# Graph aggregation layer and capacity-limited top-1 mixture-of-experts layer over 6250 nodes

A Trainium2 kernel in raw Bass, and a series of changes to it. Each change is traced through the code, then its result is given.

The main loops run 49 trips; each takes four quads of 512 edges, one block of 128 nodes and, from trip 8 on, one chunk of 128 rows for an expert. Pool gathers edge rows into `ring`, PE multiplies them by the selection tiles that DVE builds, and DVE adds the sums from `ps_q` into the node blocks of `acc`. For the node block, ACT and PE form the linear layer, DVE builds `row` and the routing, and Pool scatters `row` into `disp_d`; the chunk reads rows back from `disp_d` and passes through `up`, `hid_transposes` and `down`. Each engine issues its own fixed program, and semaphores counted by trip, visit or chunk order the engines against each other. Within DVE, `dve.drain()` separates dependent instructions, and `chains` interleaves independent step lists with one drain between rounds.

## The inputs

The reference program's inputs, by name, type and shape:

~~~text
x: float32 [6250, 256]
src: int32 [100000]
dst: int32 [100000]
L0_gnn_weight: float32 [512, 256]
L0_gnn_bias: float32 [256]
L0_ffn_gate_w: float32 [256, 8]
L0_ffn_gate_b: float32 [8]
L0_ffn_w1: float32 [8, 256, 1024]
L0_ffn_b1: float32 [8, 1024]
L0_ffn_w2: float32 [8, 1024, 256]
L0_ffn_b2: float32 [8, 256]
~~~

## The kernel

This version passes the check below. Parts that the changes do not touch are left out, as marked.

~~~python
import numpy as np
import concourse.bass as bass
from concourse import mybir
from contextlib import ExitStack
FP32 = mybir.dt.float32
BF16 = mybir.dt.bfloat16
I32 = mybir.dt.int32
I16 = mybir.dt.int16
ALU = mybir.AluOpType
ACT = mybir.ActivationFunctionType
AX = mybir.AxisListType.X
P = 128
N = 6250
D = 256
E_EDGES = 100000
NB = -(-N // P)
LAST = N - (NB - 1) * P
TQ = 4
QE = TQ * P
QH = 98
NQ = 2 * QH
QS = 4
FULLQ = E_EDGES // QE
TAIL = E_EDGES - FULLQ * QE
PAD_DST = 16383
NPART = 3
XG = 7
NG = NB // XG
EX = 8
F = 1024
JF = F // P
KD = D // P
CAP = -(-5 * N // (4 * EX))
CH = -(-CAP // P)
SLOTS = CH * P
ROW = 260
C_OFF, C_RSTD, C_GATE, C_NODE = D, D + 1, D + 2, D + 3
EPS = 1e-5
AW = D + 1
TRIPS = NQ // QS
C0 = EX
TABW = 2 * TRIPS + 6
NSLOTS = 2 * TRIPS + EX * CH + 6
RV = EX + 1
DISP_ROWS = EX * SLOTS + P
FAR = 1 << 20
def gnn_moe_layer(nc, x, src, dst, gnn_w, gnn_b, gate_w, gate_b, w1, b1, w2, b2, out):
    ds = bass.ds
    parts_d = nc.dram_tensor("parts_d", (N, NPART * D), BF16, kind="Internal").ap()
    disp_d = nc.dram_tensor("disp_d", (DISP_ROWS, ROW), FP32, kind="Internal").ap()
    ctx = ExitStack()
    with ctx:
        def sb(name, shape, dt):
            return ctx.enter_context(nc.sbuf_tensor(name, shape, dt))
        def pb(name, shape):
            return ctx.enter_context(nc.psum_tensor(name, shape, FP32))
        def sem(name):
            return ctx.enter_context(nc.semaphore(name))
# ... lines 59 to 110 left out
        def carve(flat, at, n):
            return flat[:, at:at + n]
        XW = XG * D
# ... lines 114 to 187 left out
        logit_ps = sem("logit_ps")
        logit_ready = sem("logit_ready")
        exp_ready = sem("exp_ready")
        hot_ready = sem("hot_ready")
        count_ps = sem("count_ps")
        row_ready = sem("row_ready")
        x1_out = sem("x1_out")
        disp_out = sem("disp_out")
# ... lines 196 to 198 left out
        ys_in = sem("ys_in")
        xc_ready = sem("xc_ready")
        xc_ps = sem("xc_ps")
        xct_ready = sem("xct_ready")
        hid_ps = sem("hid_ps")
        hid_ready = sem("hid_ready")
        hidt_ps = sem("hidt_ps")
        hidt_ready = sem("hidt_ready")
        y_ready = sem("y_ready")
        res_ready = sem("res_ready")
        res_out = sem("res_out")
        block = ctx.enter_context(nc.Block())
        def chunks(t):
            return t - (C0 - 1)
        @block.sync
        def _(sp):
            def load_x(g):
                blocks = XG if g < NG - 1 else XG - 1
                sp.dma_start(xin[g % 3][:, 0:blocks * D].rearrange("p (b d) -> p b d", d=D),
                             x[ds(g * (XG * P), blocks * P), :].rearrange("(b p) d -> p b d", p=P)
                             ).then_inc(xin_in[g % 3], 16)
                if g == NG - 1:
                    sp.dma_start(xin[g % 3][0:LAST, (XG - 1) * D:XG * D], x[(NB - 1) * P:N, :]
                                 ).then_inc(xin_in[g % 3], 16)
            def store_parts(g, s, blocks):
                sp.dma_start(parts_d[ds(g * (XG * P), blocks * P), :].rearrange("(b p) d -> p b d", p=P),
                             parts[s][:, 0:blocks * NPART * D].rearrange("p (b d) -> p b d", d=NPART * D)
                             ).then_inc(parts_out[s], 16)
# ... lines 227 to 260 left out
            def load_weights(e, half):
                if half == 0:
                    for k in range(KD):
                        sp.dma_start(w1_sb[:, k, ds(e * F, F)],
                                     w1[ds(e, 1), k * P:(k + 1) * P, :].rearrange("e p f -> p (e f)")
                                     ).then_inc(weights_in, 16)
                else:
                    for j in range(0, JF, 4):
                        sp.dma_start(w2_sb[:, j:j + 4, ds(e * D, D)],
                                     w2[ds(e, 1), j * P:(j + 4) * P, :].rearrange("e (j p) f -> p (e j) f", p=P)
                                     ).then_inc(weights_in, 16)
# ... lines 272 to 274 left out
            def next_block(t, known):
                if known is None:
                    sp.load([blk2], ntab[0:1, ds(t, 1)])
                    return sp.snap(sp.snap(blk2, min_val=0, max_val=NB - 2) * P)
                return known * P
            def load_node(t, known=None, rows=P):
                b = next_block(t, known)
                if not isinstance(t, int):
                    sp.wait_ge(xb_free, t)
                sp.dma_start(xb[0:rows, :], x[ds(b, rows), :]).then_inc(xb_in, 16)
            def load_xs(t):
                sp.sem_inc(sp_turn, 1)
                sp.load(code, ctab[0:1, ds(t, 1), :])
                sp.dma_start(xs[:, :], disp_d[ds(sp.snap(code[0], min_val=0, max_val=EX * SLOTS), P), :]
                             ).then_inc(xs_in, 16)
            def load_ys(t):
                sp.load(code, ctab[0:1, ds(t, 1), :])
                first = sp.snap(code[0], min_val=0, max_val=EX * SLOTS)
                e = sp.snap(code[1], min_val=0, max_val=EX - 1)
                if not isinstance(t, int):
                    sp.wait_ge(res_out, 16 * chunks(t))
                sp.dma_start(ys[:, :], disp_d[ds(first, P), :]).then_inc(ys_in, 16)
                sp.dma_start(b2_b[:, :], b2[ds(e, 1), :].to_broadcast((P, D))).then_inc(ys_in, 16)
            def trip(t, node=True, chunk=True, known=None, rows=P, next_known=None, next_rows=P, next_node=True,
                     weights=False):
                if weights:
                    load_weights(t, 0)
                if node:
                    if known is None:
                        sp.load([blk], ntab[0:1, ds(t, 1)])
                    b = sp.snap(sp.snap(blk, min_val=0, max_val=NB - 2) * P) if known is None else known * P
                    sp.wait_ge(x1_ready, t + 1)
                    sp.dma_start(out[ds(b, rows), :], row[0:rows, 0:D]).then_inc(x1_out, 16)
                    if next_node:
                        load_node(t + 1, next_known, next_rows)
                if weights:
                    load_weights(t, 1)
                if chunk:
                    sp.wait_ge(code_ready, chunks(t))
                    sp.wait_ge(xc_ready, chunks(t))
                    if node:
                        sp.sem_inc(sp_turn, 1)
                        sp.wait_ge(disp_out, 16 * t)
                        sp.wait_ge(x1_out, 16 * t)
                    load_xs(t + 1)
                    load_ys(t)
# ... lines 321 to 351 left out
        def _(pool):
# ... lines 353 to 387 left out
            AC = NB * AW // NG
# ... lines 389 to 402 left out
            def gather(t, k, half):
                free = pool.snap((t * QS + k) * TQ + 2 * half + 2)
                turn = pool.snap(t * QS + (k + 1))
                pool.wait_ge(idx_ready, turn)
                pool.wait_ge(ring_free, free)
                pool.sem_inc(pool_turn, 1)
                for j in (2 * half, 2 * half + 1):
                    pool.indirect_dma_start(
                        ring[:, (k % 2) * TQ + j, :], None, parts_d[:, :],
                        bass.IndirectOffsetOnAxis(ap=idx[:, k * TQ + j:k * TQ + j + 1], axis=0)
                    ).then_inc(gathered[(2 * k + half) % 4], 16)
            def dispatch(t, rows=P):
                pool.wait_ge(row_ready, t + 1)
                pool.sem_inc(pool_turn, 1)
                pool.indirect_dma_start(
                    disp_d[:, :], bass.IndirectOffsetOnAxis(ap=slot[0:rows, 0:1], axis=0), row[0:rows, :], None,
                    bounds_check=EX * SLOTS - 1, oob_is_err=False).then_inc(disp_out, 16)
            def results(t):
                pool.wait_ge(res_ready, chunks(t))
                pool.sem_inc(pool_turn, 1)
                pool.indirect_dma_start(
                    out[:, :], bass.IndirectOffsetOnAxis(ap=node_i[:, 0:1], axis=0), ys[:, 0:D], None,
                    bounds_check=N - 1, oob_is_err=False).then_inc(res_out, 16)
            def trip(t, quads=True, node=True, chunk=True):
                for k in range(QS):
                    for half in range(2):
                        if quads:
                            gather(t, k, half)
                    if k == 2 and node:
                        dispatch(t)
                    if k == 3 and chunk:
                        results(t)
# ... lines 435 to 456 left out
        def _(act):
            def rsqrt_start(to, of, tmp):
                act.activation(tmp, of, ACT.Ln)
                act.drain()
                return act.activation(to, tmp, ACT.Exp, scale=-0.5)
# ... lines 462 to 482 left out
            last, end, t_reg = (act.alloc_register(n) for n in ("last_node_slot", "chunk_end", "slot"))
            def prepare_node(t, known=None):
                if known is None:
                    act.load([blk], ntab[0:1, ds(t, 1)])
                    known = act.snap(blk, min_val=0, max_val=NB - 2)
                act.wait_ge(xb_in, 16 * (t + 1))
                act.wait_ge(deg_ready, t + 1)
                act.activation(cat[:, 0:D], xb[:, :], ACT.Identity, scale=rstd1[:, ds(known, 1)],
                               bias=off1[:, ds(known, 1)])
                act.activation(cat[:, D:2 * D], acc[:, ds(known * AW, D)], ACT.Identity, scale=sm[:, 21:22]
                               ).then_inc(cat_ready, 1)
            def prepare_chunk():
                act.activation(hid[:, 0:D], xs[:, 0:D], ACT.Identity, scale=xs[:, C_RSTD:C_RSTD + 1],
                               bias=xs[:, C_OFF:C_OFF + 1]).then_inc(xc_ready, 1)
            def trip(t, node=True, chunk=True, next_node=True, next_known=None):
                c = chunks(t)
                if node:
                    act.wait_ge(cat_ps, t + 1)
                    act.activation(cat_t[:, :, :], ps_a[:, :, :], ACT.Copy).then_inc(catt_ready, 1)
                if chunk:
                    act.wait_ge(xc_ps, c)
                    act.activation(xc_t, ps_t[:, 0:KD, :], ACT.Copy).then_inc(xct_ready, 1)
                    act.load(code, ctab[0:1, ds(t, 1), :])
                    e = act.snap(code[1], min_val=0, max_val=EX - 1)
                if node:
                    act.wait_ge(z_ready, t + 1)
                    act.activation(hid_t[:, KD:2 * KD, :], ps_a[:, 0:KD, :], ACT.Square,
                                   accum_out=sm[:, 0:1])
                    act.drain()
                    rsqrt_start(sm[:, 2:3], sm[:, 0:1], sm[:, 1:2]).then_inc(norm_ready, 1)
                if chunk:
                    for h in range(2):
                        act.wait_ge(hid_ps, 2 * c - 1 + h)
                        act.activation(hid[:, h * 512:(h + 1) * 512], ps_h[:, h * 512:(h + 1) * 512],
                                       ACT.Copy).then_inc(hid_ready, 1)
                if chunk:
                    for h in range(2):
                        act.wait_ge(hidt_ps, 2 * c - 1 + h)
                        for j in range(h * 4, h * 4 + 4):
                            done = act.activation(hid_t[:, j, :], ps_t[:, j, :], ACT.Relu,
                                                  bias=b1_t[:, ds(e * JF + j, 1)])
                        done.then_inc(hidt_ready, 1)
                if node:
                    act.wait_ge(var2_ready, t + 1)
                    rsqrt_start(sm[:, 12:13], sm[:, 10:11], sm[:, 11:12]).then_inc(ln2_ready, 1)
                if node:
                    act.wait_ge(stat2_ready, t + 1)
                    act.activation(cat[:, D:2 * D], row[:, 0:D], ACT.Identity, scale=row[:, C_RSTD:C_RSTD + 1],
                                   bias=row[:, C_OFF:C_OFF + 1]).then_inc(xl_ready, 1)
                if node:
                    act.wait_ge(xl_ps, t + 1)
                    act.activation(cat_t[:, 0:KD, :], ps_a[:, 0:KD, :], ACT.Copy).then_inc(xlt_ready, 1)
                    act.wait_ge(logit_ready, t + 2)
                    act.activation(g8[:, 1, :], g8[:, 0, :], ACT.Exp, bias=sm[:, 16:17],
                                   accum_out=sm[:, 17:18]).then_inc(exp_ready, 1)
                    if next_node:
                        prepare_node(t + 1, next_known)
                if chunk:
                    act.wait_ge(xs_in, 16 * (c + 1))
                    prepare_chunk()
            prepare_node(0)
            with act.Fori(0, C0) as t:
                trip(t, chunk=False)
            act.wait_ge(xs_in, 16)
            prepare_chunk()
            with act.Fori(C0, TRIPS) as t:
                trip(t)
            act.load([last], ends[0:1, 0:1])
            act.reg_mov(t_reg, TRIPS)
            with act.While(lambda: act.snap(t_reg) + 1 < act.snap(last)):
                trip(act.snap(t_reg, min_val=0, max_val=TABW - 2))
                act.reg_add(t_reg, t_reg, 1)
            trip(act.snap(t_reg, min_val=0, max_val=TABW - 2), next_known=NB - 1)
            act.reg_add(t_reg, t_reg, 1)
            trip(act.snap(t_reg, min_val=0, max_val=TABW - 1), next_node=False)
            act.reg_add(t_reg, t_reg, 1)
            act.wait_ge(ends_ready, 1)
            act.load([end], ends[0:1, 1:2])
            with act.While(lambda: act.snap(t_reg) < act.snap(end)):
                trip(act.snap(t_reg, min_val=0, max_val=NSLOTS - 1), node=False)
                act.reg_add(t_reg, t_reg, 1)
        @block.tensor
        def _(pe):
# ... lines 566 to 614 left out
            def quad(t, k, between):
                pe.reg_mov(b, regs[2 * k])
                with pe.While(lambda: pe.snap(b) < pe.snap(regs[2 * k + 1])):
                    pe.wait_ge(sel_ready, pe.snap(n) + 1)
                    pe.wait_ge(acc_done, pe.snap(n) + 2)
                    visit(t, k, (k + 1) % 2, False)
                    pe.reg_add(n, n, 1)
                    pe.reg_add(b, b, 1)
                pe.wait_ge(sel_ready, pe.snap(n) + 1)
                pe.wait_ge(acc_done, pe.snap(n) + 1)
                visit(t, k, k % 2, True, between)
                pe.reg_add(n, n, 1)
            def trip(t, quads=True, node=True, chunk=True, alone=False):
                c = chunks(t)
                if chunk and not alone:
                    pe.load(code, ctab[0:1, ds(t, 1), :])
                    e = pe.snap(code[1], min_val=0, max_val=EX - 1)
                def cat_transposes():
                    pe.wait_ge(cat_ready, t + 1)
                    pe.wait_ge(logit_ready, t + 1)
                    for k in range(2 * KD):
                        last_ = pe.transpose(ps_a[:, k, :], cat[:, k * P:(k + 1) * P], ident[:, :])
                    last_.then_inc(cat_ps, 1)
                def xc_transposes():
                    pe.wait_ge(xc_ready, c)
                    for k in range(KD):
                        last_ = pe.transpose(ps_t[:, k, :], hid[:, k * P:(k + 1) * P], ident[:, :])
                    last_.then_inc(xc_ps, 1)
                def linear(h):
                    if h == 0:
                        pe.wait_ge(catt_ready, t + 1)
                    for k in (2 * h, 2 * h + 1):
                        last_ = pe.matmul(ps_a[:, 0:KD, :], cat_t[:, k, :], gw_sb[:, k, :],
                                          start=(k == 0), stop=(k == 2 * KD - 1))
                    if h == 1:
                        last_.then_inc(z_ready, 1)
                def up(h):
                    if h == 0:
                        if node:
                            pe.wait_ge(row_ready, t + 1)
                        pe.wait_ge(xct_ready, c)
                    for k in range(KD):
                        last_ = pe.matmul(ps_h[:, h * 512:(h + 1) * 512], xc_t[:, k, :],
                                          w1_sb[:, k, ds(e * F + h * 512, 512)],
                                          start=(k == 0), stop=(k == KD - 1))
                    last_.then_inc(hid_ps, 1)
                def hid_transposes(h):
                    pe.wait_ge(hid_ready, 2 * c - 1 + h)
                    for j in range(h * 4, h * 4 + 4):
                        last_ = pe.transpose(ps_t[:, j, :], hid[:, j * P:(j + 1) * P], ident[:, :])
                    last_.then_inc(hidt_ps, 1)
                def down(js):
                    for j in js:
                        if j == 0:
                            pe.wait_ge(res_ready, c)
                        if j % 4 == 0:
                            pe.wait_ge(hidt_ready, 2 * c - 1 + j // 4)
                        last_ = pe.matmul(ps_b[:, 0:D], hid_t[:, j, :], w2_sb[:, j, ds(e * D, D)],
                                          start=(j == 0), stop=(j == JF - 1))
                    if js[-1] == JF - 1:
                        last_.then_inc(y_ready, 1)
                def xl_transposes():
                    pe.wait_ge(xl_ready, t + 1)
                    for k in range(KD):
                        last_ = pe.transpose(ps_a[:, k, :], cat[:, D + k * P:D + (k + 1) * P], ident[:, :])
                    last_.then_inc(xl_ps, 1)
                def gate():
                    pe.wait_ge(xlt_ready, t + 1)
                    for k in range(KD):
                        last_ = pe.matmul(ps_a[:, 3, 0:EX], cat_t[:, k, :], gatew_sb[:, k, :],
                                          start=(k == 0), stop=(k == KD - 1))
                    last_.then_inc(logit_ps, 1)
                def counts(rows=P):
                    pe.wait_ge(hot_ready, t + 1)
                    pe.matmul(ps_h[:, 0:EX], tri[0:rows, :], hot[0:rows, :], start=True, stop=True)
                    pe.matmul(ps_h[:, EX:2 * EX], ones[0:rows, :], hot[0:rows, :],
                              start=True, stop=True).then_inc(count_ps, 1)
                if alone:
                    return counts(LAST)
                def steps(*parts_):
                    def run():
                        for on, f, *args in parts_:
                            if on:
                                f(*args)
                    return run
                plan = [[steps(), steps((node, cat_transposes), (chunk, xc_transposes)), steps((node, counts)),
                         steps((node, linear, 0), (node, linear, 1))],
                        [steps((chunk, up, 0)), steps((chunk, up, 1)), steps(), steps()],
                        [steps((chunk, hid_transposes, 0)), steps((chunk, hid_transposes, 1)), steps(),
                         steps((chunk, down, (0, 1)))],
                        [steps((chunk, down, (2, 3))), steps((chunk, down, (4, 5))), steps((chunk, down, (6, 7))),
                         steps((node, xl_transposes), (node, gate))]]
                for k in range(QS):
                    if quads:
                        quad(t, k, plan[k])
                    else:
                        for step in plan[k]:
                            step()
                if quads:
                    pe.load(regs, qtab[0:1, ds(t * QS + QS, QS), :])
            pe.load(regs, qtab[0:1, 0:QS, :])
            with pe.Fori(0, C0) as t:
                trip(t, chunk=False)
            pe.wait_ge(weights_in, 16 * EX * (KD + JF // 4))
            with pe.Fori(C0, TRIPS) as t:
                trip(t)
            pe.load([last], ends[0:1, 0:1])
            pe.reg_mov(t_reg, TRIPS)
            with pe.While(lambda: pe.snap(t_reg) < pe.snap(last)):
                trip(pe.snap(t_reg, min_val=0, max_val=TABW - 1), quads=False)
                pe.reg_add(t_reg, t_reg, 1)
            trip(pe.snap(t_reg, min_val=0, max_val=TABW - 1), quads=False)
# ... lines 727 to 734 left out
        def _(dve):
            def newton(to, v, r, tmp):
                dve.tensor_tensor(tmp, v, r, ALU.mult)
                dve.drain()
                dve.tensor_tensor(tmp, tmp, r, ALU.mult)
                dve.drain()
                dve.tensor_scalar(tmp, tmp, -0.5, 1.5, ALU.mult, ALU.add)
                dve.drain()
                return dve.tensor_tensor(to, tmp, r, ALU.mult)
            def half_newton(v, r, to):
                dve.scalar_tensor_tensor(out=to, in0=v, scalar=r, in1=r, op0=ALU.mult, op1=ALU.mult)
                dve.drain()
                return dve.tensor_scalar(to, to, -0.5, 1.5, ALU.mult, ALU.add)
            dve.sem_inc(acc_done, 1)
            def edge_lists():
# ... lines 750 to 776 left out
                dve.tensor_copy(qtab[0:1, 0:NQ, :].rearrange("o q m -> o m q"),
                                ps_b[0:1, 0:4 * QH].rearrange("o (m q) -> o m q", m=2)).then_inc(qtab_ready, 1)
            def slot_tables():
                count, ta, tb, tc = tabs
# ... lines 781 to 806 left out
                dve.memset(other[:, 0:1], 0.0)
                dve.tensor_tensor(other[:, 1:TABW], cur[:, 0:TABW - 1], count[:, 0:TABW - 1], ALU.add)
                dve.drain()
                dve.tensor_copy(ntab[:, :], other[:, 0:TABW])
                dve.tensor_scalar(last_f[:, :], other[:, TRIPS + 1:TRIPS + 2], -1.0, float(TRIPS + NB), ALU.mult, ALU.add)
                dve.tensor_tensor(tc[:, 0:TABW - 1], other[:, 1:TABW], other[:, 0:TABW - 1], ALU.subtract)
                dve.memset(tc[:, TABW - 1:TABW], 0.0)
                dve.drain().then_inc(vrow, 1)
                dve.tensor_copy(ends[:, 0:1], last_f[:, :]).then_inc(qtab_ready, 1)
                dve.wait_ge(valid_ps, 1)
                dve.tensor_copy(valid[:, :], ps_b[:, 0:TABW])
                dve.drain().then_inc(valid_ready, 1)
                dve.memset(ps_b[:, 0:D], 0.0)
                dve.memset(ps_h[:, 0:2 * EX], 0.0)
            def stats(g):
                s = g % 2
                dve.wait_ge(xin_in[g % 3], 16 * (g // 3 + (1 if g < NG - 1 else 2)))
                x_g = xin[g % 3][:, :].rearrange("p (b d) -> p b d", d=D)
                o = s * 2 * XG
                for b in range(XG):
                    dve.bn_stats(bn1[:, b * 6:(b + 1) * 6], x_g[:, b, :])
                dve.drain()
                for b in range(XG):
                    dve.bn_aggr(mv1[:, o + 2 * b:o + 2 * b + 2], bn1[:, b * 6:(b + 1) * 6])
                dve.drain()
                dve.tensor_scalar(mv1[:, o + 1:o + 2 * XG:2], mv1[:, o + 1:o + 2 * XG:2], EPS, None,
                                  ALU.add).then_inc(var1_ready, 1)
            stats(0)
            for g in range(NG):
# ... lines 836 to 864 left out
            def quad_rows(q, k):
                dve.tensor_copy(dst_q[:, k, :], dst_t[:, ds(q, 1), :])
                dve.tensor_copy(idx[:, k * TQ:(k + 1) * TQ], src_t[:, ds(q, 1), :]).then_inc(idx_ready, 1)
            def select(k, s, b):
                dve.scalar_tensor_tensor(
                    out=sel[:, s, :, :], in0=lane[:, :].rearrange("p (j m) -> p j m", j=1).to_broadcast((P, TQ, P)),
                    scalar=block0[:, ds(b, 1)],
                    in1=dst_q[:, k, :].rearrange("p (j m) -> p j m", m=1).to_broadcast((P, TQ, P)),
                    op0=ALU.add, op1=ALU.is_equal).then_inc(sel_ready, 1)
            def add(s, b):
                to = acc[:, ds(b * AW, AW)]
                dve.tensor_tensor(to, to, ps_q[s][:, 0:AW], ALU.add).then_inc(acc_done, 1)
            n = dve.alloc_register("visits")
            b = dve.alloc_register("visit_block")
            pending = dve.alloc_register("pending_block")
            regs = [dve.alloc_register(f"quad_blocks{i}") for i in range(2 * QS)]
            dve.reg_mov(n, 0)
            dve.reg_mov(pending, 0)
            for q in range(3):
                quad_rows(q, q)
            dve.drain()
            blk = dve.alloc_register("node_block")
            last, end, t_reg = (dve.alloc_register(m) for m in ("last_node_slot", "chunk_end", "slot"))
            def select_quad(k):
                dve.reg_mov(b, regs[2 * k])
                with dve.While(lambda: dve.snap(b) < dve.snap(regs[2 * k + 1])):
                    to = dve.snap(b, min_val=0, max_val=NB - 1)
                    dve.drain()
                    dve.wait_ge(visit_done, dve.snap(n) + 2)
                    select(k, (k + 1) % 2, to)
                    add((k + 1) % 2, dve.snap(pending, min_val=0, max_val=NB - 1))
                    dve.reg_mov(pending, b)
                    dve.reg_add(n, n, 1)
                    dve.reg_add(b, b, 1)
                to = dve.snap(b, min_val=0, max_val=NB - 1)
                dve.drain()
                dve.wait_ge(visit_done, dve.snap(n) + 1)
                select(k, k % 2, to)
            def add_last(t, k):
                dve.wait_ge(visit_done, dve.snap(n) + 2)
                add((k + 1) % 2, dve.snap(pending, min_val=0, max_val=NB - 1))
                dve.reg_mov(pending, b)
                dve.reg_add(n, n, 1)
                quad_rows(t * QS + k + 3, (k + 3) % QS)
            def block_of(t, known):
                if known is None:
                    dve.load([blk], ntab[0:1, ds(t, 1)])
                    return dve.snap(blk, min_val=0, max_val=NB - 2)
                return known
            def prepare_node(t, known=None):
                c = block_of(t, known)
                dve.tensor_copy(sm[:, 26:27], node_id[:, ds(c, 1)])
                dve.tensor_scalar(sm[:, 21:22], acc[:, ds(c * AW + D, 1)], 1.0, None, ALU.max)
                dve.drain()
                dve.reciprocal(sm[:, 21:22], sm[:, 21:22]).then_inc(deg_ready, 1)
            def chains(*steps):
                steps = [list(c) for c in steps if c]
                for r in range(max(len(c) for c in steps)):
                    if r:
                        dve.drain()
                    for c in steps:
                        if r < len(c):
                            c[r]()
            def finish_row(t):
                def s0():
                    dve.wait_ge(count_ps, t + 1)
                    dve.tensor_tensor(g8[:, 6, :], ps_h[:, 0:EX], seen[:, :], ALU.add)
                    dve.tensor_scalar(sm[:, 24:25], sm[:, 19:20], float(-SLOTS), float((EX + RV) * SLOTS - 1),
                                      ALU.mult, ALU.add)
                def s1():
                    dve.tensor_tensor(g8[:, 6, :], g8[:, 6, :], hot[:, :], ALU.mult)
                    dve.tensor_tensor(seen[:, :], ps_h[:, EX:2 * EX], seen[:, :], ALU.add)
                def s2():
                    dve.tensor_reduce(sm[:, 22:23], g8[:, 6, :], AX, ALU.max)
                def s3():
                    dve.tensor_scalar(sm[:, 23:24], sm[:, 22:23], float(CAP), float(EX * SLOTS), ALU.is_gt, ALU.mult)
                    dve.tensor_tensor(sm[:, 24:25], sm[:, 22:23], sm[:, 24:25], ALU.add)
                def s4():
                    dve.tensor_tensor(slot[:, :], sm[:, 23:24], sm[:, 24:25], ALU.add).then_inc(row_ready, 1)
                return [s0, s1, s2, s3, s4]
            def new_row(t):
                dve.wait_ge(norm_ready, t + 1)
                half_newton(sm[:, 0:1], sm[:, 2:3], sm[:, 3:4])
                dve.drain()
                dve.tensor_tensor(sm[:, 4:5], sm[:, 3:4], sm[:, 2:3], ALU.mult)
                dve.drain()
                dve.wait_ge(x1_out, 16 * (t + 1))
                dve.wait_ge(disp_out, 16 * (t + 1))
                dve.scalar_tensor_tensor(out=row[:, 0:D], in0=ps_a[:, 0:KD, :].rearrange("p k d -> p (k d)"), scalar=sm[:, 4:5], in1=xb[:, :],
                                         op0=ALU.mult, op1=ALU.add)
                dve.drain().then_inc(xb_free, 1)
                dve.tensor_tensor(row[:, 0:D], row[:, 0:D], gb_sb[:, :], ALU.add).then_inc(x1_ready, 1)
                dve.drain()
                dve.bn_stats(bn[:, :], row[:, 0:D])
                dve.drain()
                dve.bn_aggr(sm[:, 8:10], bn[:, :])
                dve.drain()
                dve.tensor_scalar(sm[:, 10:11], sm[:, 9:10], EPS, None, ALU.add).then_inc(var2_ready, 1)
                dve.tensor_copy(row[:, C_NODE:C_NODE + 1], sm[:, 26:27])
            def normalise_row(t):
                dve.wait_ge(ln2_ready, t + 1)
                half_newton(sm[:, 10:11], sm[:, 12:13], sm[:, 13:14])
                dve.tensor_scalar(sm[:, 14:15], sm[:, 8:9], sm[:, 12:13], -1.0, ALU.mult, ALU.mult)
                dve.drain()
                dve.tensor_tensor(row[:, C_RSTD:C_RSTD + 1], sm[:, 13:14], sm[:, 12:13], ALU.mult)
                dve.tensor_tensor(row[:, C_OFF:C_OFF + 1], sm[:, 13:14], sm[:, 14:15], ALU.mult)
                dve.drain().then_inc(stat2_ready, 1)
            def route(t):
                def s0():
                    dve.wait_ge(logit_ps, t + 1)
                    dve.tensor_tensor(g8[:, 0, :], ps_a[:, 3, 0:EX], gateb_sb[:, :], ALU.add)
                def s1():
                    dve.tensor_reduce(sm[:, 16:17], g8[:, 0, :], AX, ALU.max, negate=True).then_inc(logit_ready, 1)
                def s2():
                    dve.wait_ge(exp_ready, t + 1)
                    dve.reciprocal(sm[:, 18:19], sm[:, 17:18])
                def s3():
                    dve.tensor_scalar(g8[:, 2, :], g8[:, 1, :], sm[:, 18:19], None, ALU.mult)
                def s4():
                    dve.tensor_reduce(row[:, C_GATE:C_GATE + 1], g8[:, 2, :], AX, ALU.max)
                def s5():
                    dve.scalar_tensor_tensor(out=g8[:, 3, :], in0=g8[:, 2, :], scalar=row[:, C_GATE:C_GATE + 1],
                                             in1=rev9[:, :], op0=ALU.is_equal, op1=ALU.mult)
                def s6():
                    dve.tensor_reduce(sm[:, 25:26], g8[:, 3, :], AX, ALU.max)
                def s7():
                    dve.tensor_scalar(sm[:, 19:20], sm[:, 25:26], valid[:, ds(t, 1)], None, ALU.mult)
                def s8():
                    dve.tensor_scalar(hot[:, :], rev9[:, :], sm[:, 19:20], None, ALU.is_equal).then_inc(hot_ready, 1)
                return [s0, s1, s2, s3, s4, s5, s6, s7, s8]
            def choose(t, whole=True):
                lim, least = (float((CAP // P) * P), float(P)) if whole else (float(CAP), 1.0)
                have, cand, hit, take = (g8[0:1, r, :] for r in (4, 5, 4, 7))
                def s0():
                    dve.scalar_tensor_tensor(out=have, in0=seen[0:1, :], scalar=lim, in1=taken[:, :],
                                             op0=ALU.min, op1=ALU.subtract)
                def s1():
                    dve.scalar_tensor_tensor(out=cand, in0=have, scalar=least, in1=rev[0:1, :],
                                             op0=ALU.is_ge, op1=ALU.mult)
                def s2():
                    dve.tensor_reduce(sm[0:1, 27:28], cand, AX, ALU.max)
                def s3():
                    dve.tensor_scalar(hit, rev[0:1, :], sm[0:1, 27:28], None, ALU.is_equal)
                    dve.tensor_scalar(sm[0:1, 28:29], sm[0:1, 27:28], 1.0, -1.0, ALU.max, ALU.mult)
                def s4():
                    dve.tensor_tensor(take, hit, taken[:, :], ALU.mult)
                    dve.tensor_scalar(ctab[0:1, ds(t + 2, 1), 1], sm[0:1, 28:29], float(EX), None, ALU.add)
                def s5():
                    dve.tensor_reduce(sm[0:1, 29:30], take, AX, ALU.max)
                    dve.scalar_tensor_tensor(out=taken[:, :], in0=hit, scalar=float(P), in1=taken[:, :],
                                             op0=ALU.mult, op1=ALU.add)
                def s6():
                    dve.scalar_tensor_tensor(out=sm[0:1, 30:31], in0=sm[0:1, 27:28], scalar=float(-SLOTS),
                                             in1=sm[0:1, 29:30], op0=ALU.mult, op1=ALU.add)
                def s7():
                    dve.tensor_scalar(ctab[0:1, ds(t + 2, 1), 0], sm[0:1, 30:31], float(EX * SLOTS), None, ALU.add)
                def s8():
                    dve.sem_inc(code_ready, 1)
                return [s0, s1, s2, s3, s4, s5, s6, s7, s8]
            def result(t, node):
                c = chunks(t)
                y, keep, lim = b2_b, cat[:, 0:D], cat[:, D:2 * D]
                def s0():
                    if node:
                        dve.wait_ge(cat_ps, t + 1)
                    dve.wait_ge(y_ready, c)
                    dve.wait_ge(ys_in, 32 * c)
                    dve.tensor_tensor(y[:, :], ps_b[:, 0:D], b2_b[:, :], ALU.add)
                def s1():
                    dve.tensor_scalar(y[:, :], y[:, :], ys[:, C_GATE:C_GATE + 1], None, ALU.mult)
                def s2():
                    dve.tensor_scalar(lim, y[:, :], -1e4, 1e4, ALU.max, ALU.min)
                    dve.tensor_tensor(keep, y[:, :], y[:, :], ALU.is_equal)
                def s3():
                    dve.tensor_tensor(lim, lim, keep, ALU.mult)
                def s4():
                    dve.tensor_scalar(keep.bitcast(I32), y[:, :], 0.0, 0.0, ALU.mult, ALU.is_equal)
                def s5():
                    dve.copy_predicated(lim, keep.bitcast(I32), y[:, :])
                    dve.tensor_copy(node_i[:, :], ys[:, C_NODE:C_NODE + 1])
                def s6():
                    dve.tensor_tensor(ys[:, 0:D], lim, ys[:, 0:D], ALU.add)
                def s7():
                    dve.sem_inc(res_ready, 1)
                return [s0, s1, s2, s3, s4, s5, s6, s7]
            def trip(t, quads=True, node=True, chunk=True, known=None, next_node=True, next_known=None):
                if quads:
                    dve.wait_ge(cat_ready, t + 1)
                    add_last(t, 0)
                    select_quad(1)
                chains(finish_row(t) if node else [], result(t, node) if chunk else [])
                if quads:
                    add_last(t, 1)
                    select_quad(2)
                if quads:
                    add_last(t, 2)
                    select_quad(3)
                if node:
                    new_row(t)
                    normalise_row(t)
                if quads:
                    add_last(t, 3)
                    dve.load(regs, qtab[0:1, ds(t * QS + QS, QS), :])
                    select_quad(0)
                if node and next_node:
                    prepare_node(t + 1, next_known)
                chains(route(t) if node else [], choose(t, whole=node) if chunk and next_node else [])
            dve.sem_inc(hot_ready, 1)
            dve.sem_inc(logit_ready, 1)
            dve.sem_inc(code_ready, 1)
            dve.wait_ge(const_in, 16 * 4)
            prepare_node(0)
            dve.wait_ge(cat_ready, 1)
            dve.load(regs, qtab[0:1, 0:QS, :])
            select_quad(0)
            with dve.Fori(0, C0) as t:
                trip(t, chunk=False)
            with dve.Fori(C0, TRIPS) as t:
                trip(t)
            dve.drain()
            dve.wait_ge(visit_done, dve.snap(n) + 2)
            add((NQ - 1) % 2, dve.snap(pending, min_val=0, max_val=NB - 1))
            dve.drain()
            dve.load([last], ends[0:1, 0:1])
            dve.reg_mov(t_reg, TRIPS)
            with dve.While(lambda: dve.snap(t_reg) + 1 < dve.snap(last)):
                trip(dve.snap(t_reg, min_val=TRIPS, max_val=TABW - 4), quads=False)
                dve.reg_add(t_reg, t_reg, 1)
            trip(dve.snap(t_reg, min_val=TRIPS, max_val=TABW - 4), quads=False, next_known=NB - 1)
# ... lines 1094 to 1122 left out
_INS = ["x", "src", "dst", "L0_gnn_weight", "L0_gnn_bias", "L0_ffn_gate_w", "L0_ffn_gate_b",
        "L0_ffn_w1", "L0_ffn_b1", "L0_ffn_w2", "L0_ffn_b2"]
def kernel(**inputs):
# ... lines 1126 to 1129 left out
    for name in _INS:
        a = np.ascontiguousarray(inputs[name])
        arrays[f"in_{name}"] = a
        args.append(nc.dram_tensor(f"in_{name}", a.shape, mybir.dt.from_np(a.dtype), kind="ExternalInput").ap())
    args.append(nc.dram_tensor("out_0", (N, D), FP32, kind="ExternalOutput").ap())
# ... lines 1135 to 1138 left out
~~~

## The check

Each version is built for the chip and then run in the instruction-level simulator with its race detector on. The run must end, and the outputs must be finite and agree with the reference within bounds. A version can fail by a data race (a PSUM bank conflict among them), a semaphore race, a deadlock, NaN or inf, wrong values, a read of memory that it has not written, or a refusal by the build. The simulator fills memory that was never written with NaN and refuses most reads of bytes that still belong to an earlier tile.

## Change 1, to the kernel above

~~~diff
--- before.py
+++ after.py
@@ -697,9 +697,9 @@
                             if on:
                                 f(*args)
                     return run
-                plan = [[steps(), steps((node, cat_transposes), (chunk, xc_transposes)), steps((node, counts)),
+                plan = [[steps(), steps((node, cat_transposes), (chunk, xc_transposes)), steps(),
                          steps((node, linear, 0), (node, linear, 1))],
-                        [steps((chunk, up, 0)), steps((chunk, up, 1)), steps(), steps()],
+                        [steps((node, counts), (chunk, up, 0)), steps((chunk, up, 1)), steps(), steps()],
                         [steps((chunk, hid_transposes, 0)), steps((chunk, hid_transposes, 1)), steps(),
                          steps((chunk, down, (0, 1)))],
                         [steps((chunk, down, (2, 3))), steps((chunk, down, (4, 5))), steps((chunk, down, (6, 7))),
@@ -817,7 +817,6 @@
                 dve.tensor_copy(valid[:, :], ps_b[:, 0:TABW])
                 dve.drain().then_inc(valid_ready, 1)
                 dve.memset(ps_b[:, 0:D], 0.0)
-                dve.memset(ps_h[:, 0:2 * EX], 0.0)
             def stats(g):
                 s = g % 2
                 dve.wait_ge(xin_in[g % 3], 16 * (g // 3 + (1 if g < NG - 1 else 2)))
~~~

The change moves `counts` from the third step of the first quad's plan to just ahead of `up(0)` in the second quad's plan, and drops the memset of `ps_h[:, 0:2 * EX]`. Two things are to be checked: whether `count_ps` and `row_ready` can each still be reached when `counts` runs directly before `up(0)`, and whether every read of `ps_h[:, 0:2 * EX]` follows a matmul that wrote it.

On DVE, `select_quad(1)` issues its closing `select(k, k % 2, to)` before the `chains` call in which `finish_row` waits for `count_ps` at t + 1. PE enters quad 1's closing visit on `sel_ready` and `acc_done` at n + 1, and the selects and adds that raise them lie ahead of that wait. `counts` needs `hot_ready` at t + 1: the starting 1 plus t earlier calls of `route`. Between the old place and the new one PE passes `linear`, which waits for ACT's `catt_ready`, and quad 1's loop visits, whose selects and adds also lie ahead of that wait; Pool issues quad 1's gathers ahead of its `dispatch(t)`. So `count_ps` arrives, `s4` raises `row_ready`, and `up(0)`, next on PE, proceeds.

`finish_row` reads `ps_h[:, 0:EX]` in `s0` and `ps_h[:, EX:2 * EX]` in `s1`, both behind that wait. The two matmuls of `counts` write exactly these 16 columns with `start=True`, and the second carries the increment; the Trainium skill's TensorE page has matmuls complete in program order. ACT's copies of `ps_h` wait for `hid_ps`, after `up` has written all 512 columns of the half. No read depends on the dropped zeros.

Verdict: it passes the check.

Result: the version passed the check.

## Change 2, on top of change 1

~~~diff
--- before.py
+++ after.py
@@ -205,6 +205,7 @@
         hidt_ps = sem("hidt_ps")
         hidt_ready = sem("hidt_ready")
         y_ready = sem("y_ready")
+        y_read = sem("y_read")
         res_ready = sem("res_ready")
         res_out = sem("res_out")
         block = ctx.enter_context(nc.Block())
@@ -532,14 +533,15 @@
                 if node:
                     act.wait_ge(xl_ps, t + 1)
                     act.activation(cat_t[:, 0:KD, :], ps_a[:, 0:KD, :], ACT.Copy).then_inc(xlt_ready, 1)
-                    act.wait_ge(logit_ready, t + 2)
-                    act.activation(g8[:, 1, :], g8[:, 0, :], ACT.Exp, bias=sm[:, 16:17],
-                                   accum_out=sm[:, 17:18]).then_inc(exp_ready, 1)
                     if next_node:
                         prepare_node(t + 1, next_known)
                 if chunk:
                     act.wait_ge(xs_in, 16 * (c + 1))
                     prepare_chunk()
+                if node:
+                    act.wait_ge(logit_ready, t + 2)
+                    act.activation(g8[:, 1, :], g8[:, 0, :], ACT.Exp, bias=sm[:, 16:17],
+                                   accum_out=sm[:, 17:18]).then_inc(exp_ready, 1)
             prepare_node(0)
             with act.Fori(0, C0) as t:
                 trip(t, chunk=False)
@@ -650,8 +652,6 @@
                         last_.then_inc(z_ready, 1)
                 def up(h):
                     if h == 0:
-                        if node:
-                            pe.wait_ge(row_ready, t + 1)
                         pe.wait_ge(xct_ready, c)
                     for k in range(KD):
                         last_ = pe.matmul(ps_h[:, h * 512:(h + 1) * 512], xc_t[:, k, :],
@@ -666,7 +666,9 @@
                 def down(js):
                     for j in js:
                         if j == 0:
-                            pe.wait_ge(res_ready, c)
+                            pe.wait_ge(y_read, c)
+                            if node:
+                                pe.wait_ge(row_ready, t + 1)
                         if j % 4 == 0:
                             pe.wait_ge(hidt_ready, 2 * c - 1 + j // 4)
                         last_ = pe.matmul(ps_b[:, 0:D], hid_t[:, j, :], w2_sb[:, j, ds(e * D, D)],
@@ -686,8 +688,10 @@
                     last_.then_inc(logit_ps, 1)
                 def counts(rows=P):
                     pe.wait_ge(hot_ready, t + 1)
-                    pe.matmul(ps_h[:, 0:EX], tri[0:rows, :], hot[0:rows, :], start=True, stop=True)
-                    pe.matmul(ps_h[:, EX:2 * EX], ones[0:rows, :], hot[0:rows, :],
+                    if chunk:
+                        pe.wait_ge(y_read, c)
+                    pe.matmul(ps_b[:, D:D + EX], tri[0:rows, :], hot[0:rows, :], start=True, stop=True)
+                    pe.matmul(ps_b[:, D + EX:D + 2 * EX], ones[0:rows, :], hot[0:rows, :],
                               start=True, stop=True).then_inc(count_ps, 1)
                 if alone:
                     return counts(LAST)
@@ -924,15 +928,17 @@
                     for c in steps:
                         if r < len(c):
                             c[r]()
+            def nothing():
+                pass
             def finish_row(t):
                 def s0():
                     dve.wait_ge(count_ps, t + 1)
-                    dve.tensor_tensor(g8[:, 6, :], ps_h[:, 0:EX], seen[:, :], ALU.add)
+                    dve.tensor_tensor(g8[:, 6, :], ps_b[:, D:D + EX], seen[:, :], ALU.add)
                     dve.tensor_scalar(sm[:, 24:25], sm[:, 19:20], float(-SLOTS), float((EX + RV) * SLOTS - 1),
                                       ALU.mult, ALU.add)
                 def s1():
                     dve.tensor_tensor(g8[:, 6, :], g8[:, 6, :], hot[:, :], ALU.mult)
-                    dve.tensor_tensor(seen[:, :], ps_h[:, EX:2 * EX], seen[:, :], ALU.add)
+                    dve.tensor_tensor(seen[:, :], ps_b[:, D + EX:D + 2 * EX], seen[:, :], ALU.add)
                 def s2():
                     dve.tensor_reduce(sm[:, 22:23], g8[:, 6, :], AX, ALU.max)
                 def s3():
@@ -1028,7 +1034,7 @@
                         dve.wait_ge(cat_ps, t + 1)
                     dve.wait_ge(y_ready, c)
                     dve.wait_ge(ys_in, 32 * c)
-                    dve.tensor_tensor(y[:, :], ps_b[:, 0:D], b2_b[:, :], ALU.add)
+                    dve.tensor_tensor(y[:, :], ps_b[:, 0:D], b2_b[:, :], ALU.add).then_inc(y_read, 1)
                 def s1():
                     dve.tensor_scalar(y[:, :], y[:, :], ys[:, C_GATE:C_GATE + 1], None, ALU.mult)
                 def s2():
@@ -1051,22 +1057,22 @@
                     dve.wait_ge(cat_ready, t + 1)
                     add_last(t, 0)
                     select_quad(1)
-                chains(finish_row(t) if node else [], result(t, node) if chunk else [])
+                chains(result(t, node) if chunk else [], ([nothing] if chunk else []) + finish_row(t) if node else [])
                 if quads:
                     add_last(t, 1)
                     select_quad(2)
                 if quads:
                     add_last(t, 2)
                     select_quad(3)
+                    dve.load(regs, qtab[0:1, ds(t * QS + QS, QS), :])
                 if node:
                     new_row(t)
+                    if next_node:
+                        prepare_node(t + 1, next_known)
                     normalise_row(t)
                 if quads:
                     add_last(t, 3)
-                    dve.load(regs, qtab[0:1, ds(t * QS + QS, QS), :])
                     select_quad(0)
-                if node and next_node:
-                    prepare_node(t + 1, next_known)
                 chains(route(t) if node else [], choose(t, whole=node) if chunk and next_node else [])
             dve.sem_inc(hot_ready, 1)
             dve.sem_inc(logit_ready, 1)
~~~

The change moves the counts to `ps_b`, adds `y_read`, runs ACT's Exp after its `prepare_node`, and calls DVE's `prepare_node` between `new_row` and `normalise_row`. Two things are to be checked: whether the copy into `row[:, C_NODE:C_NODE + 1]` is ordered before `prepare_node` rewrites `sm[:, 26:27]`, and whether the `acc` block `prepare_node` releases is complete and unwritten until ACT has read it.

`new_row` ends with `dve.tensor_scalar(sm[:, 10:11], sm[:, 9:10], EPS, None, ALU.add)` and `dve.tensor_copy(row[:, C_NODE:C_NODE + 1], sm[:, 26:27])`; its last `dve.drain()` stands before both. Next comes `prepare_node(t + 1, next_known)`, which loads a register and issues `dve.tensor_copy(sm[:, 26:27], node_id[:, ds(c, 1)])`. In the version it starts from, the drains of `normalise_row` lay between these copies. Now nothing does, so in trip 0 the column is rewritten with its read unsynchronised: a data race on `sm`. The Trainium skill's VectorE page measures stale data for a read straight after a write with no semaphore between them, and gives no measurement for a write behind a read in one queue, so what is certain is that this breaks the check's rule.

`prepare_node` also raises `deg_ready`, on which ACT reads `acc[:, ds(known * AW, D)]`. `add_last(t, 3)` and the loop adds of `select_quad(0)` follow it, while the wait on `cat_ready` that holds adds back stands at the next trip's top. That is a second, real fault, met later because those adds are issued after `prepare_node` and `normalise_row`.

Verdict: it fails with a data race.

Result: the version failed with a data race.

~~~text
RaceCondition: Single-core race (core 0)
WRITE(sm) without proper synchronization with prior op READ(sm) which is DVE instruction #295, but this WRITE is only synchronized with DVE instructions through #293.
Prior Instruction I-3721 : DVE TensorCopy out=[dt.float32@row_set+259:[[260, 128], [1, 1]]] in=[dt.float32@sm_set+26:[[32, 128], [1, 1]]] 
Current Instruction I-3729 : DVE TensorCopy out=[dt.float32@sm_set+26:[[32, 128], [1, 1]]] in=[dt.float32@node_id_set:R[DVE_tmp_3732][[49, 128], [1, 1]]] 
~~~

## Change 3, on top of change 1

~~~diff
--- before.py
+++ after.py
@@ -205,6 +205,7 @@
         hidt_ps = sem("hidt_ps")
         hidt_ready = sem("hidt_ready")
         y_ready = sem("y_ready")
+        y_read = sem("y_read")
         res_ready = sem("res_ready")
         res_out = sem("res_out")
         block = ctx.enter_context(nc.Block())
@@ -532,14 +533,15 @@
                 if node:
                     act.wait_ge(xl_ps, t + 1)
                     act.activation(cat_t[:, 0:KD, :], ps_a[:, 0:KD, :], ACT.Copy).then_inc(xlt_ready, 1)
-                    act.wait_ge(logit_ready, t + 2)
-                    act.activation(g8[:, 1, :], g8[:, 0, :], ACT.Exp, bias=sm[:, 16:17],
-                                   accum_out=sm[:, 17:18]).then_inc(exp_ready, 1)
                     if next_node:
                         prepare_node(t + 1, next_known)
                 if chunk:
                     act.wait_ge(xs_in, 16 * (c + 1))
                     prepare_chunk()
+                if node:
+                    act.wait_ge(logit_ready, t + 2)
+                    act.activation(g8[:, 1, :], g8[:, 0, :], ACT.Exp, bias=sm[:, 16:17],
+                                   accum_out=sm[:, 17:18]).then_inc(exp_ready, 1)
             prepare_node(0)
             with act.Fori(0, C0) as t:
                 trip(t, chunk=False)
@@ -650,8 +652,6 @@
                         last_.then_inc(z_ready, 1)
                 def up(h):
                     if h == 0:
-                        if node:
-                            pe.wait_ge(row_ready, t + 1)
                         pe.wait_ge(xct_ready, c)
                     for k in range(KD):
                         last_ = pe.matmul(ps_h[:, h * 512:(h + 1) * 512], xc_t[:, k, :],
@@ -666,7 +666,9 @@
                 def down(js):
                     for j in js:
                         if j == 0:
-                            pe.wait_ge(res_ready, c)
+                            pe.wait_ge(y_read, c)
+                            if node:
+                                pe.wait_ge(row_ready, t + 1)
                         if j % 4 == 0:
                             pe.wait_ge(hidt_ready, 2 * c - 1 + j // 4)
                         last_ = pe.matmul(ps_b[:, 0:D], hid_t[:, j, :], w2_sb[:, j, ds(e * D, D)],
@@ -686,8 +688,10 @@
                     last_.then_inc(logit_ps, 1)
                 def counts(rows=P):
                     pe.wait_ge(hot_ready, t + 1)
-                    pe.matmul(ps_h[:, 0:EX], tri[0:rows, :], hot[0:rows, :], start=True, stop=True)
-                    pe.matmul(ps_h[:, EX:2 * EX], ones[0:rows, :], hot[0:rows, :],
+                    if chunk:
+                        pe.wait_ge(y_read, c)
+                    pe.matmul(ps_b[:, D:D + EX], tri[0:rows, :], hot[0:rows, :], start=True, stop=True)
+                    pe.matmul(ps_b[:, D + EX:D + 2 * EX], ones[0:rows, :], hot[0:rows, :],
                               start=True, stop=True).then_inc(count_ps, 1)
                 if alone:
                     return counts(LAST)
@@ -924,15 +928,17 @@
                     for c in steps:
                         if r < len(c):
                             c[r]()
+            def nothing():
+                pass
             def finish_row(t):
                 def s0():
                     dve.wait_ge(count_ps, t + 1)
-                    dve.tensor_tensor(g8[:, 6, :], ps_h[:, 0:EX], seen[:, :], ALU.add)
+                    dve.tensor_tensor(g8[:, 6, :], ps_b[:, D:D + EX], seen[:, :], ALU.add)
                     dve.tensor_scalar(sm[:, 24:25], sm[:, 19:20], float(-SLOTS), float((EX + RV) * SLOTS - 1),
                                       ALU.mult, ALU.add)
                 def s1():
                     dve.tensor_tensor(g8[:, 6, :], g8[:, 6, :], hot[:, :], ALU.mult)
-                    dve.tensor_tensor(seen[:, :], ps_h[:, EX:2 * EX], seen[:, :], ALU.add)
+                    dve.tensor_tensor(seen[:, :], ps_b[:, D + EX:D + 2 * EX], seen[:, :], ALU.add)
                 def s2():
                     dve.tensor_reduce(sm[:, 22:23], g8[:, 6, :], AX, ALU.max)
                 def s3():
@@ -951,6 +957,7 @@
                 dve.wait_ge(disp_out, 16 * (t + 1))
                 dve.scalar_tensor_tensor(out=row[:, 0:D], in0=ps_a[:, 0:KD, :].rearrange("p k d -> p (k d)"), scalar=sm[:, 4:5], in1=xb[:, :],
                                          op0=ALU.mult, op1=ALU.add)
+                dve.tensor_copy(row[:, C_NODE:C_NODE + 1], sm[:, 26:27])
                 dve.drain().then_inc(xb_free, 1)
                 dve.tensor_tensor(row[:, 0:D], row[:, 0:D], gb_sb[:, :], ALU.add).then_inc(x1_ready, 1)
                 dve.drain()
@@ -959,7 +966,6 @@
                 dve.bn_aggr(sm[:, 8:10], bn[:, :])
                 dve.drain()
                 dve.tensor_scalar(sm[:, 10:11], sm[:, 9:10], EPS, None, ALU.add).then_inc(var2_ready, 1)
-                dve.tensor_copy(row[:, C_NODE:C_NODE + 1], sm[:, 26:27])
             def normalise_row(t):
                 dve.wait_ge(ln2_ready, t + 1)
                 half_newton(sm[:, 10:11], sm[:, 12:13], sm[:, 13:14])
@@ -1028,7 +1034,7 @@
                         dve.wait_ge(cat_ps, t + 1)
                     dve.wait_ge(y_ready, c)
                     dve.wait_ge(ys_in, 32 * c)
-                    dve.tensor_tensor(y[:, :], ps_b[:, 0:D], b2_b[:, :], ALU.add)
+                    dve.tensor_tensor(y[:, :], ps_b[:, 0:D], b2_b[:, :], ALU.add).then_inc(y_read, 1)
                 def s1():
                     dve.tensor_scalar(y[:, :], y[:, :], ys[:, C_GATE:C_GATE + 1], None, ALU.mult)
                 def s2():
@@ -1051,22 +1057,22 @@
                     dve.wait_ge(cat_ready, t + 1)
                     add_last(t, 0)
                     select_quad(1)
-                chains(finish_row(t) if node else [], result(t, node) if chunk else [])
+                chains(result(t, node) if chunk else [], ([nothing] if chunk else []) + finish_row(t) if node else [])
                 if quads:
                     add_last(t, 1)
                     select_quad(2)
                 if quads:
                     add_last(t, 2)
                     select_quad(3)
+                    dve.load(regs, qtab[0:1, ds(t * QS + QS, QS), :])
                 if node:
                     new_row(t)
+                    if next_node:
+                        prepare_node(t + 1, next_known)
                     normalise_row(t)
                 if quads:
                     add_last(t, 3)
-                    dve.load(regs, qtab[0:1, ds(t * QS + QS, QS), :])
                     select_quad(0)
-                if node and next_node:
-                    prepare_node(t + 1, next_known)
                 chains(route(t) if node else [], choose(t, whole=node) if chunk and next_node else [])
             dve.sem_inc(hot_ready, 1)
             dve.sem_inc(logit_ready, 1)
~~~

The change moves the counts to `ps_b` behind `y_read`, delays ACT's Exp, calls DVE's `prepare_node` before `normalise_row`, and puts the `C_NODE` copy before `new_row`'s `xb_free` drain. Two things are to be checked: whether `y_read` can reach `c` for every call of `counts`, the `alone` one included, and whether `add_last(t, 3)` and `select_quad(0)` leave alone the `acc` block ACT reads.

In a chunk trip `chains` takes `result(t, node)` first, and `[nothing]` pushes `finish_row` back one round, so DVE issues the add that raises `y_read` before it waits for `count_ps`. `result` runs once per chunk trip and c is t - 7, so in the printed calls `y_read` reaches the c that `counts` asks for; trips 0 to 7 skip the wait. No printed call passes `alone`; that call lies past every printed loop.

`prepare_node(t + 1, next_known)` raises `deg_ready` to t + 2 ahead of `normalise_row`. ACT passes `stat2_ready` at t + 1, then `xb_in` and `deg_ready`, and reads `acc[:, ds(known * AW, D)]`. Behind the drain that raises `stat2_ready`, DVE's `add_last(t, 3)` adds into block `pending` of `acc`. The wait on `cat_ready` that keeps adds off until ACT has read stands at the next trip's top, after this add and those of `select_quad(0)`.

`ntab` starts at block 0, and slot 0 is prepared before any edge is added and cannot finish a block, so slot 1, which ACT reads here in trip 0, still names block 0; a block averages 2041 edges against 2048 per trip, so the add closing trip 0 falls there too. Read and write are unordered: a data race on `acc`.

Verdict: it fails with a data race.

Result: the version failed with a data race.

~~~text
RaceCondition: Single-core race (core 0)
READ(acc) without proper synchronization with prior op WRITE(acc) which is DVE instruction #304, but this READ is only synchronized with DVE instructions through #303.
Prior Instruction I-3761 : DVE TensorTensor out=[dt.float32@acc_set:R[DVE_tmp_3766][[12593, 128], [1, 257]]] in=[dt.float32@acc_set:R[DVE_tmp_3766][[12593, 128], [1, 257]], dt.float32@ps_q0_set:[[512, 128], [1, 257]]] op=AluOpType.add  update:S[acc_done]++1
Current Instruction I-1131 : ACT Activation out=[dt.float32@cat_set+256:[[512, 128], [1, 256]]] in=[dt.float32@acc_set:R[Activation_tmp_1129][[12593, 128], [1, 256]], 0, dt.float32@sm_set+21:[[32, 128], [1, 1]], 0] func=ActivationFunctionType.Identity  update:S[cat_ready]++1
~~~

## Change 4, to the kernel above

~~~diff
--- before.py
+++ after.py
@@ -540,6 +540,10 @@
                 if chunk:
                     act.wait_ge(xs_in, 16 * (c + 1))
                     prepare_chunk()
+                if node:
+                    act.wait_ge(logit_ready, t + 2)
+                    act.activation(g8[:, 1, :], g8[:, 0, :], ACT.Exp, bias=sm[:, 16:17],
+                                   accum_out=sm[:, 17:18]).then_inc(exp_ready, 1)
             prepare_node(0)
             with act.Fori(0, C0) as t:
                 trip(t, chunk=False)
@@ -650,8 +654,6 @@
                         last_.then_inc(z_ready, 1)
                 def up(h):
                     if h == 0:
-                        if node:
-                            pe.wait_ge(row_ready, t + 1)
                         pe.wait_ge(xct_ready, c)
                     for k in range(KD):
                         last_ = pe.matmul(ps_h[:, h * 512:(h + 1) * 512], xc_t[:, k, :],
~~~

The change adds a second Exp activation with its own `exp_ready` increment at the end of ACT's `trip`, and removes the wait on `row_ready` from `up(0)`. Two things are to be checked: whether `finish_row` has read the counts in `ps_h[:, 0:2 * EX]` before `up(0)` writes there, and whether `exp_ready` and the writes of `g8[:, 1, :]` and `sm[:, 17:18]` stay in step with `route`.

`counts` writes `ps_h[:, 0:EX]` and `ps_h[:, EX:2 * EX]` in quad 0, and `up(0)` writes `ps_h[:, 0:512]` in quad 1. With the wait on `row_ready` gone, `up(0)` waits only for ACT's `xct_ready`. `finish_row` reads the counts after `select_quad(1)`, whose closing select is also what admits PE to that visit, so `s0` and `s1` have no order against `up(0)`. This fault needs a chunk, and chunks start at trip `C0`, which is 8.

The old Exp stays, so ACT's `trip` holds two, both waiting for `logit_ready` at t + 2 and both writing `g8[:, 1, :]` and `sm[:, 17:18]`. In trip 0, `s1` of `route` takes `logit_ready` from 1 to 2. The first Exp raises `exp_ready` to 1, and DVE goes on to `s2` and then `s3`, which reads `g8[:, 1, :]`.

After `prepare_node`, the second Exp finds `logit_ready` already at 2 and writes `g8[:, 1, :]` again. No semaphore tells ACT that `s3` has read: a data race, eight trips ahead of the other fault. `exp_ready` also rises by two per trip, so later waits in `route` pass early.

Verdict: it fails with a data race.

Result: the version failed with a data race.

~~~text
RaceCondition: Single-core race (core 0)
WRITE(g8) without proper synchronization with prior op READ(g8) which is DVE instruction #312, but this WRITE is only synchronized with DVE instructions through #310.
Prior Instruction I-3839 : DVE TensorScalarPtr out=[dt.float32@g8_set+16:[[64, 128], [1, 8]]] in=[dt.float32@g8_set+8:[[64, 128], [1, 8]], dt.float32@sm_set+18:[[32, 128], [1, 1]]] op0=AluOpType.mult reverse0=False op1=AluOpType.bypass reverse1=False apply_transpose=False is_tensor_scalar_addr=False is_scalar_tensor_tensor=False is_tensor_tensor_scan=False negate_second_output=False 
[cut]
~~~

## Change 5, to the kernel above

~~~diff
--- before.py
+++ after.py
@@ -205,6 +205,7 @@
         hidt_ps = sem("hidt_ps")
         hidt_ready = sem("hidt_ready")
         y_ready = sem("y_ready")
+        y_read = sem("y_read")
         res_ready = sem("res_ready")
         res_out = sem("res_out")
         block = ctx.enter_context(nc.Block())
@@ -817,7 +818,6 @@
                 dve.tensor_copy(valid[:, :], ps_b[:, 0:TABW])
                 dve.drain().then_inc(valid_ready, 1)
                 dve.memset(ps_b[:, 0:D], 0.0)
-                dve.memset(ps_h[:, 0:2 * EX], 0.0)
             def stats(g):
                 s = g % 2
                 dve.wait_ge(xin_in[g % 3], 16 * (g // 3 + (1 if g < NG - 1 else 2)))
@@ -925,6 +925,8 @@
                     for c in steps:
                         if r < len(c):
                             c[r]()
+            def nothing():
+                pass
             def finish_row(t):
                 def s0():
                     dve.wait_ge(count_ps, t + 1)
@@ -952,6 +954,7 @@
                 dve.wait_ge(disp_out, 16 * (t + 1))
                 dve.scalar_tensor_tensor(out=row[:, 0:D], in0=ps_a[:, 0:KD, :].rearrange("p k d -> p (k d)"), scalar=sm[:, 4:5], in1=xb[:, :],
                                          op0=ALU.mult, op1=ALU.add)
+                dve.tensor_copy(row[:, C_NODE:C_NODE + 1], sm[:, 26:27])
                 dve.drain().then_inc(xb_free, 1)
                 dve.tensor_tensor(row[:, 0:D], row[:, 0:D], gb_sb[:, :], ALU.add).then_inc(x1_ready, 1)
                 dve.drain()
@@ -960,7 +963,6 @@
                 dve.bn_aggr(sm[:, 8:10], bn[:, :])
                 dve.drain()
                 dve.tensor_scalar(sm[:, 10:11], sm[:, 9:10], EPS, None, ALU.add).then_inc(var2_ready, 1)
-                dve.tensor_copy(row[:, C_NODE:C_NODE + 1], sm[:, 26:27])
             def normalise_row(t):
                 dve.wait_ge(ln2_ready, t + 1)
                 half_newton(sm[:, 10:11], sm[:, 12:13], sm[:, 13:14])
~~~

The change declares `y_read` and `nothing` without using them, drops the memset of `ps_h[:, 0:2 * EX]`, and moves the `C_NODE` copy in `new_row` ahead of the drain that increments `xb_free`. Two things are to be checked: whether `counts` writes `ps_h[:, 0:2 * EX]` before any read of it, and whether the earlier copy finds `sm[:, 26:27]` current and `row` released by its readers.

`finish_row` reads `ps_h[:, 0:EX]` in `s0` and `ps_h[:, EX:2 * EX]` in `s1`, behind `dve.wait_ge(count_ps, t + 1)`. In trip t, PE's `counts` is call t + 1; its two matmuls write these 16 columns with `start=True`, and the second carries the increment. In a trip with a node block `up(0)` overwrites them only after `row_ready`, raised by `s4`, and ACT's copies follow `hid_ps`, when `up` has filled all 512 columns. So a matmul has written every column that is read.

`sm[:, 26:27]` is written by `prepare_node(t)`, in the trip before or ahead of the loop, and a `dve.drain()` follows there. Its next write, in `prepare_node(t + 1)`, comes after the drains of `new_row` and `normalise_row`.

`C_NODE` is column 259. Within the trips SP stores columns 0 to 255 and ACT reads 0 to 257; Pool's `dispatch` alone sends all 260. The copy stands behind `dve.wait_ge(disp_out, 16 * (t + 1))`, the total after `dispatch(t)`, and the next dispatch waits for `row_ready` at t + 2, many drains later. The neighbouring write covers columns 0 to 255, so it does not meet the copy.

Verdict: it passes the check.

Result: the version passed the check.
